# A change to a kernel

A Trainium2 kernel in raw Bass. Each change is traced through the code before it is run; then its result is given, and at the end why.

## The inputs

From the reference program:

~~~python
kernel_name = 'mk_conv_preact_d2_conv_nchw512_r2_ba38c7'
~~~

The reference program's inputs, by name, type and shape:

~~~text
x: float32 [4, 256, 32, 32]
L0_conv_ln_w: float32 [256]
L0_conv_ln_b: float32 [256]
L0_conv_q_w: float32 [256, 256]
L0_conv_k_w: float32 [256, 256]
L0_conv_v_w: float32 [256, 256]
L0_conv_o_w: float32 [256, 256]
L0_conv_W1: float32 [8, 32, 32]
L0_conv_b1: float32 [8, 1, 32]
L0_conv_ttt_ln_w: float32 [8, 32]
L0_conv_ttt_ln_b: float32 [8, 32]
L0_conv_lr_w: float32 [8, 1, 256]
L0_conv_lr_b: float32 [8, 1, 1]
L0_conv_tok_idx_delta: float32 [16]
L0_conv_post_w: float32 [256]
L0_conv_post_b: float32 [256]
L1_conv_W: float32 [256, 281]
L1_conv_bias: float32 [256]
~~~

## The kernel

This version passes the check below. Parts that the changes do not touch are left out, as marked.

~~~python
from contextlib import ExitStack
import numpy as np
import concourse.bass as bass
from concourse import mybir
F32 = mybir.dt.float32
ALU = mybir.AluOpType
ACT = mybir.ActivationFunctionType
AX = mybir.AxisListType
ds = bass.ds
P = 128
B, C, H, W_ = 4, 256, 32, 32
N = H * W_
NT = B * N
J = C // P
NH, HD, CS = 8, 32, 16
NC = N // CS
E = 2
BLK = 512
NBLK = NT // BLK
PER = N // BLK
GROUP = 8
KS = 5
S = KS * KS
PAD = KS // 2
RB = 4
NRB = H // RB
# ... lines 27 to 33 stand in the diff
def columns(widths):
    at, out = 0, {}
    for name, w in widths.items():
        out[name] = (at, w)
        at += w
# ... lines 39 to 41 left out
def build(nc, x, out, wq, wk, wv, wo, wlr, wx, ws, params, consts, rope):
    ctx = ExitStack()
    with ctx:
        def sb(name, shape):
            return ctx.enter_context(nc.sbuf_tensor(name, shape, F32))
        def sem(name):
            return ctx.enter_context(nc.semaphore(name))
        X = sb("X", [P, J, NT])
        KP = sb("KP", [P, J, NT])
        QP = sb("QP", [P, J, NT])
        KN = sb("KN", [P, J, NT])
        TT = sb("TT", [P, J, NT])
        par = sb("par", [P, NPARAM])
# ... lines 55 to 61 stand in the diff
        used = [0]
        def scol(n):
            used[0] += n
            assert used[0] <= 512
            return small[:, used[0] - n:used[0]]
# ... lines 67 to 73 stand in the diff
        b0 = scol(HD)
        stat = scol(J * B * 2 * 6)
        mv = scol(J * B * 2)
# ... lines 77 to 83 stand in the diff
                return v
            r = eng.alloc_register(f"count{len(counts)}")
            counts.append(r)
            eng.reg_mov(r, v)
            return eng.snap(r, min_val=1, max_val=1 << 12)
        class Carve:
            def __init__(self):
                self.at = 0
            def __call__(self, *dims):
# ... lines 93 to 97 left out
                    return v
                names = "abcdef"[:len(dims)]
                return v.rearrange(f"p ({' '.join(names)}) -> p {' '.join(names)}",
                                   **dict(zip(names, dims)))
# ... lines 102 to 107 stand in the diff
            return cst[0:rows, at + i:at + i + n]
        ident, mean_c, mean_g = ccol("ident"), ccol("mean_c"), ccol("mean_g")
        def group_norm(block, src, tag, extra_vector=None, extra_loads=None):
            s_bn, s_mv, s_g1, s_gc, s_dev, s_g2, s_var, s_sd, s_r, s_a = (
                sem(f"{tag}_{n}") for n in ("bn", "mv", "g1", "gc", "dev", "g2", "var", "sd", "r", "a"))
            s_in = [sem(f"{tag}_in{b}") for b in range(B)]
            s_par = sem(f"{tag}_par")
# ... lines 115 to 120 left out
            def _(dve):
                for b in range(B):
                    for j in range(J):
# ... lines 124 to 126 left out
                        for h in range(PER):
                            nc.vector.bn_stats(
                                st[:, PER * k + h, :],
                                src[:, j, b * N + h * BLK:b * N + (h + 1) * BLK]).then_inc(s_bn, 1)
# ... lines 131 to 135 left out
                nc.vector.tensor_copy(gm, PS[:, 0, 0:2 * B * J]).then_inc(s_gc, 1)
                dve.wait_ge(s_gc, 1)
                dve.wait_ge(s_mv, B * J)
                m2 = mv.rearrange("p (k t) -> p k t", t=2)
                g2 = gm.rearrange("p (k t) -> p k t", t=2)
                nc.vector.tensor_tensor(gdev, m2[:, :, 0], g2[:, :, 0], ALU.subtract).then_inc(s_dev, 1)
# ... lines 142 to 167 left out
        s_k0 = sem("s_k0")
# ... lines 169 to 174 left out
        with nc.Block() as block:
            s_d = sem("derive")
            def derive(dve, s_par):
# ... lines 178 to 183 left out
                nc.vector.tensor_scalar(neg_g, pcol("g", 0, E), -1.0, None, ALU.mult).then_inc(s_d, 1)
                nc.vector.tensor_tensor(bbg, pcol("bb", 0, E), pcol("g", 0, E), ALU.mult).then_inc(s_d, 1)
# ... lines 186 to 188 left out
                link(nc.vector.tensor_tensor(tok, ccol("inv_t"), pcol("delta", 0, CS), ALU.add))
# ... lines 190 to 195 left out
                link(nc.vector.tensor_scalar(upd_mask, ccol("emask"), tok[:, CS - 1:CS], -1.0,
                                             ALU.mult, ALU.mult))
                link(nc.vector.tensor_scalar(ones_blk[:, :], ccol("chunk_ones"), tok[:, CS - 1:CS], -1.0,
                                             ALU.mult, ALU.mult))
# ... lines 200 to 205 left out
                link(nc.vector.scalar_tensor_tensor(
                    b0, gdev[:, J:J + 1].broadcast_to([P, HD]), -1.0 / HD, pcol("b1_row", 0, HD),
                    ALU.mult, ALU.add))
            @block.gpsimd
# ... lines 210 to 216 stand in the diff
        sq = carve(J, BLK)
        sd = carve(BLK)
        kc, ksw = carve(2, BLK), carve(2, BLK)
        wkv = carve(J, 2 * C)
# ... lines 221 to 225 left out
        def layer_norm(tag, src, sq, sd, eps, w, b, scale):
            q = {n: sem(f"{tag}_{n}") for n in ("in", "mean", "xc", "sq", "var", "sd", "rs", "xh", "xn")}
# ... lines 228 to 244 left out
            def act_square(act, i, first):
                if not first:
                    act.wait_ge(q["var"], i + 0)
                for j in range(J):
                    act.wait_ge(s_k0, 2)
                    act.wait_ge(q["xc"], i * J + j + 1)
                    nc.scalar.activation(sq[:, j, :], tile(i, j), ACT.Square).then_inc(q["sq"], 1)
# ... lines 252 to 268 left out
                    nc.vector.tensor_tensor(tile(i, j), tile(i, j), sd, ALU.mult).then_inc(q["xh"], 1)
            def act_affine(act, i):
                for j in range(J):
                    act.wait_ge(s_k0, 2)
                    act.wait_ge(q["xh"], i * J + j + 1)
                    nc.scalar.activation(tile(i, j), tile(i, j), ACT.Identity, scale=pcol(w, j),
                                         bias=pcol(b, j)).then_inc(q["xn"], 1)
# ... lines 276 to 285 left out
        with nc.Block() as block:
# ... lines 287 to 344 left out
                def body(i, first, last):
                    pe.wait_ge(q1["xn"], i * J + J)
                    if not last:
                        pe_mean(pe, i + 1, False)
                    for m in range(3):
                        proj(i, m, first)
                    if not last:
                        pe_var(pe, i + 1, False)
                    for m in range(3, NPJ):
                        proj(i, m, first)
# ... lines 355 to 377 left out
                def body(i, first, last):
                    if not last:
                        dve_center(dve, i + 1)
                    for m in range(2):
                        rope_in(i, m, first)
                    if not last:
                        dve_scale(dve, i + 1)
                    for m in range(2, 2 * J):
                        rope_in(i, m, first)
                    if not first:
                        finish_target(i - 1)
# ... lines 389 to 398 left out
            def _(pool):
                def rope_out(i, m):
# ... lines 401 to 403 left out
                    done = value(pool, i * (2 * J) + (m + 1))
# ... lines 405 to 409 left out
                    nc.gpsimd.tensor_tensor(dst, ksw[:, t, :], kc[:, t, :], ALU.add).then_inc(s_rope, 1)
# ... lines 411 to 415 left out
            def _(act):
                def v_out(i, j):
                    act.wait_ge(s_proj, i * NPJ + 2 * J + j + 1)
                    nc.scalar.activation(TT[:, j, ds(i * BLK, BLK)], PS[:, 2 + 2 * J + j, :], ACT.Identity,
                                         scale=neg_g[:, j:j + 1], bias=bbg[:, j:j + 1]).then_inc(s_tt, 1)
                def lr_out(i):
                    act.wait_ge(s_proj, i * NPJ + NPJ)
                    nc.scalar.activation(X[0:NH, 0, ds(i * BLK, BLK)], PS[0:NH, 2, :], ACT.Identity,
                                         bias=pcol("lr_b", rows=NH)).then_inc(s_lr, 1)
# ... lines 425 to 428 left out
                def body(i, last):
                    if not last:
                        norm(i + 1, False)
                    for j in range(J):
                        v_out(i, j)
                    lr_out(i)
# ... lines 435 to 439 left out
                    act_a(act, i + 2)
                    body(i, False)
                body(NBLK - 2, False)
                body(NBLK - 1, True)
# ... lines 444 to 456 stand in the diff
                        tr = nc.tensor.transpose(PS[:, 0, (s * B + b) * NH:(s * B + b + 1) * NH],
                                                 X[0:NH, 0, b * N + s * P:b * N + (s + 1) * P],
                                                 ident[0:NH, 0:NH])
                tr.then_inc(s_tr, 1)
                pe.wait_ge(s_cp, 1)
                for n in range(8):
                    if n >= 2:
                        pe.wait_ge(s_mask, n - 1)
# ... lines 465 to 472 stand in the diff
                    dve.wait_ge(s_spread, n + 1)
                    if n:
                        dve.wait_ge(s_lrh, n)
                    nc.vector.tensor_tensor(
                        lrm.rearrange("p (k h) -> p k h", h=NH),
                        PS[:, 1 + n % 2, 0:256].rearrange("p (k h) -> p k h", h=NH),
                        ccol("headmask").unsqueeze(1).broadcast_to([P, 8 * B, NH]), ALU.mult).then_inc(s_mask, 1)
                    dve.wait_ge(s_mask, n + 1)
                    nc.vector.tensor_reduce(
                        lrh.rearrange("p (s n) b -> p s n b", n=8)[:, :, n, :],
                        lrm.rearrange("p (s b h) -> p s b h", b=B, h=NH), AX.X, ALU.add).then_inc(s_lrh, 1)
            @block.sync
            def _(sp):
                sp.wait_ge(s_tr, 1)
                for k in range(J):
                    for a2 in range(2):
                        for e in range(E):
                            a = 2 * k + a2
                            r = 2 * HD * a2 + HD * e
                            sp.dma_start(X[HD * a:HD * a + HD, e, :], QP[r:r + HD, k, :]).then_inc(s_qperm, 16)
# ... lines 493 to 564 stand in the diff
                            for e in range(E):
                                o = 2 * HD * a2 + HD * e
                                for b in range(B):
                                    nc.tensor.matmul(PS[o:o + HD, WB + k, b * HD:b * HD + HD],
                                                     KHX[p][HD * a:HD * a + HD, e, b, :],
                                                     GL[p][HD * a:HD * a + HD, b, :],
# ... lines 571 to 749 stand in the diff
                def out_store(c):
                    act.wait_ge(q["zt"], c + 1)
# ... lines 752 to 785 stand in the diff
                sp.wait_ge(s_qperm, 16 * 2 * J * E)
        carve = Carve()
        sq, sd = carve(J, BLK), carve(BLK)
        with nc.Block() as block:
            s_pre, s_wo, s_o, s_x1 = (sem(n) for n in ("pre", "wo", "o", "x1"))
            s_xr = [sem(f"xr{b}") for b in range(B)]
            def add_bias(act, i, j):
                act.wait_ge(s_pre, i * J + j + 1)
                return nc.scalar.activation(blk_of(TT[:, j, :], i), blk_of(TT[:, j, :], i), ACT.Identity,
                                            bias=pcol("bb", j))
            q2, ot, act_a, pe_mean, dve_center, act_square, pe_var, act_sd, dve_scale, act_affine = \
# ... lines 797 to 803 left out
            def _(pe):
                pe.wait_ge(s_wo, 16)
                def body(i, first, last):
                    pe.wait_ge(q2["xn"], i * J + J)
                    if not last:
                        pe_mean(pe, i + 1, False)
                    for m in range(J):
                        if m == J - 1 and not last:
                            pe_var(pe, i + 1, False)
                        if not first:
                            pe.wait_ge(s_x1, (i - 1) * J + m + 1)
                        for j in range(J):
                            mm = nc.tensor.matmul(PS[:, 2 + m, :], wsm[:, j, m * P:(m + 1) * P], ot(i, j),
                                                  start=(j == 0), stop=(j == J - 1))
                        mm.then_inc(s_o, 1)
# ... lines 819 to 867 left out
        NXP = J * XW * W_
        XP = [flat(KP)[:, s * NXP:(s + 1) * NXP].rearrange("p (j r x) -> p j r x", j=J, x=W_)
# ... lines 870 to 875 left out
        carve = Carve()
        DST, SRC = [], [G.rearrange("p (r w) -> p r w", w=RW * XW)]
        at = [flat(QP), NG]
        for k, (r, w, _, kept) in enumerate(STAGES):
# ... lines 880 to 896 left out
        with nc.Block() as block:
# ... lines 898 to 984 left out
                def body(b, first):
                    for k, (r, w, sh, kept) in enumerate(STAGES):
                        dve.wait_ge(s_tmp, b * NS + k + 1)
                        nc.vector.scalar_tensor_tensor(DST[k], SRC[k][:, :, 0:kept], ccol("shift_off", k, 1),
                                                       TMP[k], ALU.mult, ALU.add).then_inc(s_st, 1)
                    dve.wait_ge(s_st, b * NS + NS)
                    D = DST[-1].rearrange("p (a r) w -> p a (r w)", r=KS)
                    nc.vector.tensor_tensor(DSQ, D, D, ALU.mult).then_inc(s_dsq, 1)
                    dve.wait_ge(s_dsq, b + 1)
                    nc.vector.tensor_reduce(nrm, DSQ, AX.X, ALU.add).then_inc(s_dss, 1)
                    dve.wait_ge(s_dsd, b + 1)
                    nc.vector.reciprocal(nrm, nrm).then_inc(s_dr, 1)
                    dve.wait_ge(s_dr, b + 1)
                    if not first:
                        dve.wait_ge(s_dt, b + 0)
                    nc.vector.tensor_tensor(DN, D, nrm.unsqueeze(2).broadcast_to([P, NRB, S]), ALU.mult
                                            ).then_inc(s_dn, 1)
# ... lines 1002 to 1005 left out
            def _(act):
# ... lines 1007 to 1040 left out
                def relu(b, p, first):
                    if not first:
                        act.wait_ge(s_out[p], (b - p) * (CV * 8))
                    for k in range(CV):
                        h, o = divmod(k, J)
                        act.wait_ge(s_conv, b * CV + k + 1)
                        nc.scalar.activation(YB[p][:, k, :], PS[:, 6 + k % 2, :], ACT.Relu,
                                             bias=pcol("conv_b", o)).then_inc(s_relu, 1)
# ... lines 1049 to 1061 left out
                stages(B - 1)
                dt_copy(B - 1, False)
                relu(B - 1, 1, False)
def constants():
    p = np.arange(P)
# ... lines 1067 to 1072 stand in the diff
    c["emask"] = row_e[:, None] == np.arange(E)
    c["emask_k"] = ((p // HD) % E)[:, None] == np.arange(E)
    col_e, col_t = np.divmod(np.arange(E * CS), CS)
    c["causal"] = (row_e[:, None] == col_e) & (row_t[:, None] <= col_t)
    c["headmask"] = (row_head[:, None] == np.arange(NH)) / HD
# ... lines 1078 to 1086 left out
    rope = np.stack([np.tile(np.concatenate([cos, cos]), (P // HD, 1)),
                     np.tile(np.concatenate([-sin, sin]), (P // HD, 1))], 1)
# ... lines 1089 to 1130 left out
~~~

## The check

Each version is built for the chip and then run in the instruction-level simulator with its race detector on. The run must end, and the outputs must be finite and agree with the reference within bounds. A version can fail by a data race, a semaphore race, a deadlock, NaN or inf, wrong values, a read of memory that it has not written, or a refusal by the build. The simulator fills memory that was never written with NaN and refuses most reads of bytes that still belong to an earlier tile.

## Change 1, to the kernel above

~~~diff
--- before.py
+++ after.py
@@ -27,7 +27,7 @@
 RW = RB + 2 * PAD
 XW = W_ + 2 * PAD
 EPS_GN, EPS_LN, EPS_IN, EPS_NORM = 1e-5, 1e-5, 1e-6, 1e-6
-CONST = dict(ident=P, mean_c=P, mean_g=P, chunk_ones=P, emask=E, emask_k=E, causal=E * CS, headmask=NH, inv_t=CS,
+CONST = dict(ident=P, center_h=P, mean_c=P, mean_g=P, chunk_ones=P, emask=E, emask_k=E, causal=E * CS, headmask=NH, inv_t=CS,
              shift_on=7, shift_off=7, spread=8 * P)
 PARAM = dict(ln_w=J, ln_b=J, post_w=J, post_b=J, conv_b=J, g=E, bb=E, g_row=HD, b1_row=HD,
              delta=CS, lr_b=1, w1=J * HD)
@@ -55,7 +55,7 @@
         small = sb("small", [P, 512])
         lrh = sb("lrh", [P, NC, B])
         wsm = sb("wsm", [P, J, C])
-        work = sb("work", [P, 6720])
+        work = sb("work", [P, 7424])
         def pcol(name, i=0, n=1, rows=P):
             at = PARAM_AT[name][0] + i
             return par[0:rows, at:at + n]
@@ -67,7 +67,8 @@
         gn_a, gn_c = scol(B * J), scol(B * J)
         eps5, eps6 = scol(1), scol(1)
         neg_g, bbg = scol(E), scol(E)
-        g2row = scol(HD)
+        gpair = scol(2 * HD)
+        g2row = gpair[:, HD:2 * HD]
         amask = scol(E * CS)
         upd_mask = scol(E)
         w0 = scol(J * HD)
@@ -77,7 +78,7 @@
         gm = scol(J * B * 2)
         gdev = scol(J * B)
         tok = scol(CS)
-        neg_mean = scol(B)
+        one = scol(1)
         counts = []
         def value(eng, v):
             if isinstance(v, int):
@@ -102,6 +103,7 @@
         PS = ctx.enter_context(nc.psum_tensor("PS", [P, 8, BLK], F32))
         cst = sb("cst", [P, NCONST])
         ones_blk = sb("ones_blk", [P, P])
+        mask2 = sb("mask2", [P, B * 2 * E * CS])
         def ccol(name, i=0, n=None, rows=P):
             at, w = CONST_AT[name]
             n = w - i if n is None else n
@@ -210,7 +212,8 @@
             def _(pool):
                 pool.memset(eps5, EPS_GN).then_inc(s_k0, 1)
                 pool.memset(eps6, EPS_IN).then_inc(s_k0, 1)
-                pool.memset(neg_mean, -1.0 / HD).then_inc(s_k0, 1)
+                pool.memset(one, 1.0).then_inc(s_k0, 1)
+                pool.memset(gpair[:, 0:HD], 1.0).then_inc(s_k0, 1)
             group_norm(block, X, "gn1", derive, first_loads)
         carve = Carve()
         cosT, sinT = carve(N), carve(N)
@@ -444,13 +447,27 @@
         lrt = work[:, 0:NBLK * B * NH].rearrange("p (s b h) -> p s b h", s=8, b=B)
         lrm = work[:, 256:512]
         with nc.Block() as block:
-            s_sig, s_tr, s_cp, s_spread, s_mask, s_lrh, s_qperm = (
-                sem(n) for n in ("sig", "lr_tr", "lr_cp", "lr_spread", "lr_mask", "lr_h", "qperm"))
+            s_sig, s_tr, s_cp, s_spread, s_mask, s_lrh, s_qperm, s_ct, s_ctc = (
+                sem(n) for n in ("sig", "lr_tr", "lr_cp", "lr_spread", "lr_mask", "lr_h", "qperm", "center",
+                                 "centered"))
+            NCT = 4
             @block.scalar
             def _(act):
                 nc.scalar.activation(X[0:NH, 0, :], X[0:NH, 0, :], ACT.Sigmoid).then_inc(s_sig, 1)
+                for n in range(J * NBLK):
+                    act.wait_ge(s_ct, n + 1)
+                    nc.scalar.activation(TT[:, n % J, (n // J) * BLK:(n // J + 1) * BLK], PS[:, 3 + n % NCT, :],
+                                         ACT.Copy).then_inc(s_ctc, 1)
             @block.tensor
             def _(pe):
+                def center(n):
+                    if n >= NCT:
+                        pe.wait_ge(s_ctc, n - NCT + 1)
+                    nc.tensor.matmul(PS[:, 3 + n % NCT, :], ccol("center_h"),
+                                     TT[:, n % J, (n // J) * BLK:(n // J + 1) * BLK], start=True, stop=True
+                                     ).then_inc(s_ct, 1)
+                for n in range(NCT):
+                    center(n)
                 pe.wait_ge(s_sig, 1)
                 for b in range(B):
                     for s in range(8):
@@ -465,8 +482,16 @@
                     nc.tensor.matmul(PS[:, 1 + n % 2, 0:256], ccol("spread", n * P, P),
                                      lrt.rearrange("p s b h -> p (s b h)"), start=True, stop=True
                                      ).then_inc(s_spread, 1)
+                    if NCT + n < J * NBLK:
+                        center(NCT + n)
+                for n in range(NCT + 8, J * NBLK):
+                    center(n)
             @block.vector
             def _(dve):
+                m4 = mask2.rearrange("p (b s m) -> p b s m", b=B, s=2)
+                nc.vector.tensor_copy(m4[:, :, 0, :], amask.unsqueeze(1).broadcast_to([P, B, E * CS]))
+                nc.vector.tensor_copy(m4[:, :, 1, :].rearrange("p b (e t) -> p b e t", e=E),
+                                      upd_mask.unsqueeze(1).unsqueeze(3).broadcast_to([P, B, E, CS]))
                 dve.wait_ge(s_tr, 1)
                 nc.vector.tensor_copy(lrt.rearrange("p s b h -> p (s b h)"), PS[:, 0, 0:256]).then_inc(s_cp, 1)
                 for n in range(8):
@@ -493,72 +518,83 @@
         carve = Carve()
         KT2 = [carve(J * B, E, CS) for _ in range(2)]
         QT2 = [carve(J * B, E, CS) for _ in range(2)]
-        R = [carve(J, B, HD + CS) for _ in range(2)]
+        R = [carve(J, B, HD + 2 * CS) for _ in range(2)]
         TK = [carve(2, B, E, CS) for _ in range(2)]
         TKH = [carve(2, B, HD) for _ in range(2)]
         KHX = [carve(E, B, HD) for _ in range(2)]
-        AM = [carve(B, E, CS) for _ in range(2)]
+        S1 = [carve(B * 2, CS) for _ in range(2)]
+        AM = [carve(B, 2, E, CS) for _ in range(2)]
         Bs = [carve(B, HD) for _ in range(2)]
-        Z, SQ, XH, GR = (carve(B, HD) for _ in range(4))
+        ZP, XP = carve(2, B, HD), carve(2, B, HD)
+        SQ, Y0, Y1, YL, WX = (carve(B, HD) for _ in range(5))
         GL = [carve(B, HD) for _ in range(2)]
-        Y = carve(2, B, HD)
-        ZQ, SQQ, ZN, ZT = (carve(B, HD) for _ in range(4))
-        ss, sd1, rl, m12 = carve(B), carve(B), carve(B), carve(2, B)
-        sz, mx, mcor = carve(B), carve(B), carve(B)
+        ZQ = [carve(B, HD) for _ in range(2)]
+        SQQ, ZN, ZT = (carve(B, HD) for _ in range(3))
+        sz = carve(2 * B)
+        ss, sd1, rl, m2, m2r = (carve(B) for _ in range(5))
         ssq, sdq = carve(B), carve(B)
         def bc(v, n=HD):
             return v.unsqueeze(2).broadcast_to([P, v.shape[1], n])
-        def grow(v):
-            return v.unsqueeze(1).broadcast_to([P, B, HD])
         WB, BB, ZB, QB = 0, 2, (3, 4), (5, 6)
+        ZW = HD + 2 * CS
         with nc.Block() as block:
-            names = ("init wcopy bcopy kt2 qt2 qr stage tkh khx base qbase am z sq ss sd r xh y1 y yp m w v u "
-                     "rl gl upd attn sz mx mx2 mc mcor zq sqq ssq sdq rq zn zt ot").split()
+            names = ("init wcopy bcopy kt2 qt2 qr kr stage tkh khx base qbase corr s1 am z sq sz zc ss sd r xp "
+                     "y yl yp m mr w rl gl upd attn zq sqq ssq sdq rq zn zt ot").split()
             q = {n: sem(f"scan_{n}") for n in names}
             def chunk(t, c):
                 return t.rearrange("p j (b n) -> p (j b) n", b=B)[:, :, ds(c * CS, CS)]
+            def past(c, n):
+                return c >= n if isinstance(c, int) else n <= 2
+            def run_chunks(eng, body):
+                body(0, 0)
+                body(1, 1)
+                with eng.Fori(1, NC // 2 - 2) as pair:
+                    c = pair * 2
+                    body(c, 0)
+                    body(c + 1, 1)
+                for c in range(NC - 4, NC):
+                    body(c, c % 2)
+            is_last = lambda c: isinstance(c, int) and c == NC - 1
+            near_end = lambda c: isinstance(c, int) and c >= NC - 2
             @block.tensor
             def _(pe):
                 for k in range(J):
                     nc.tensor.matmul(PS[:, WB + k, 0:B * HD].rearrange("p (b d) -> p b d", b=B), ident,
-                                     grow(w0[:, k * HD:(k + 1) * HD]), start=True, stop=True,
-                                     skip_group_check=True)
+                                     w0[:, k * HD:(k + 1) * HD].unsqueeze(1).broadcast_to([P, B, HD]),
+                                     start=True, stop=True, skip_group_check=True)
                 nc.tensor.matmul(PS[:, BB, 0:B * HD].rearrange("p (b d) -> p b d", b=B), ident,
-                                 grow(b0), start=True, stop=True, skip_group_check=True).then_inc(q["init"], 1)
-                def body(c, p, early):
-                    last_but_one, now = value(pe, c - 1), value(pe, c + 1)
+                                 b0.unsqueeze(1).broadcast_to([P, B, HD]), start=True, stop=True,
+                                 skip_group_check=True).then_inc(q["init"], 1)
+                def add_b(bank, width, p):
+                    return nc.tensor.matmul(
+                        PS[:, bank, 0:B * width].rearrange("p (b n) -> p b n", b=B)[:, :, 0:HD], ident, Bs[p],
+                        start=False, stop=False, skip_group_check=True)
+                def base(n, p, ready, state):
                     pe.wait_ge(q["init"], 1)
-                    pe.wait_ge(q["kt2"], now)
-                    pe.wait_ge(q["qr"], c + 1)
-                    pe.wait_ge(q["wcopy"], c + 1)
-                    if not early:
-                        pe.wait_ge(q["am"], last_but_one)
+                    pe.wait_ge(q["kt2"], ready)
+                    pe.wait_ge(q["qr"], ready)
+                    pe.wait_ge(q["kr"], min(n + 1, NC - 1) if isinstance(n, int) else ready)
+                    pe.wait_ge(q["wcopy"], state)
+                    pe.wait_ge(q["bcopy"], state)
                     for b in range(B):
                         for k in range(J):
                             for a2 in range(2):
                                 r, a = 2 * HD * a2, 2 * k + a2
-                                mm = nc.tensor.matmul(
-                                    PS[HD * a:HD * a + HD, ZB[p], b * 48:b * 48 + 48],
+                                nc.tensor.matmul(
+                                    PS[HD * a:HD * a + HD, ZB[p], b * ZW:b * ZW + ZW],
                                     KT2[p][r:r + 64, k * B + b, :, :].rearrange("p e t -> p (e t)"),
-                                    R[p][r:r + 64, k, b, :], start=True, stop=True, skip_group_check=True)
-                    mm.then_inc(q["base"], 1)
-                    pe.wait_ge(q["init"], 1)
-                    pe.wait_ge(q["qt2"], now)
-                    if not early:
-                        pe.wait_ge(q["zq"], last_but_one)
-                    for b in range(B):
-                        for k in range(J):
-                            for a2 in range(2):
-                                r, a = 2 * HD * a2, 2 * k + a2
-                                mm = nc.tensor.matmul(
-                                    PS[HD * a:HD * a + HD, QB[p], b * HD:b * HD + HD],
-                                    QT2[p][r:r + 64, k * B + b, :, :].rearrange("p e t -> p (e t)"),
-                                    R[p][r:r + 64, k, b, 0:HD], start=(b == 0), stop=False,
+                                    R[p][r:r + 64, k, b, :], start=(b == 0), stop=False,
                                     skip_group_check=True)
-                    mm.then_inc(q["qbase"], 1)
-                    pe.wait_ge(q["init"], 1)
-                    pe.wait_ge(q["khx"], now)
-                    pe.wait_ge(q["gl"], now)
+                def grads(o, width, bank, p, part):
+                    for a in range(4):
+                        for b in range(B):
+                            mm = nc.tensor.matmul(PS[HD * a:HD * a + HD, bank, b * width:b * width + HD],
+                                                  AM[p][HD * a:HD * a + HD, b, part, :, :].rearrange(
+                                                      "p e t -> p (e t)"),
+                                                  GL[p][HD * a:HD * a + HD, b, :],
+                                                  start=False, stop=True, skip_group_check=True)
+                    return mm
+                def update(p):
                     for k in range(J):
                         for a2 in range(2):
                             a = 2 * k + a2
@@ -571,179 +607,210 @@
                                                      start=False, stop=True, skip_group_check=True)
                     nc.tensor.matmul(PS[:, BB, 0:B * HD], ones_blk[:, :], GL[p].rearrange("p b d -> p (b d)"),
                                      start=False, stop=True, skip_group_check=True).then_inc(q["upd"], 1)
+                def body(c, p):
+                    o = 1 - p
+                    done, now, nxt = value(pe, c), value(pe, c + 1), value(pe, c + 2)
+                    before = value(pe, c - 1) if past(c, 2) else None
+                    if past(c, 1):
+                        pe.wait_ge(q["init"], 1)
+                        pe.wait_ge(q["gl"], done)
+                        pe.wait_ge(q["am"], done)
+                        pe.wait_ge(q["s1"], now)
+                        grads(c, ZW, ZB[p], o, 1).then_inc(q["corr"], 1)
+                        pe.wait_ge(q["init"], 1)
+                        pe.wait_ge(q["khx"], done)
+                        update(o)
+                        grads(c, HD, QB[o], o, 0).then_inc(q["attn"], 1)
+                    else:
+                        base(0, 0, 1, 1)
+                        add_b(ZB[0], ZW, 0).then_inc(q["base"], 1)
+                    if not is_last(c):
+                        base(c + 1, o, nxt, now)
+                        add_b(ZB[o], ZW, p).then_inc(q["base"], 1)
                     pe.wait_ge(q["init"], 1)
-                    pe.wait_ge(q["am"], now)
-                    for a in range(4):
-                        for b in range(B):
-                            mm = nc.tensor.matmul(PS[HD * a:HD * a + HD, QB[p], b * HD:b * HD + HD],
-                                                  AM[p][HD * a:HD * a + HD, b, :, :].rearrange("p e t -> p (e t)"),
-                                                  GL[p][HD * a:HD * a + HD, b, :],
-                                                  start=False, stop=True, skip_group_check=True)
-                    mm.then_inc(q["attn"], 1)
-                body(0, 0, True)
-                body(1, 1, True)
-                with pe.Fori(1, NC // 2) as pair:
-                    c = pair * 2
-                    body(c, 0, False)
-                    body(c + 1, 1, False)
+                    pe.wait_ge(q["qt2"], now)
+                    pe.wait_ge(q["wcopy"], now)
+                    pe.wait_ge(q["bcopy"], now)
+                    if past(c, 2):
+                        pe.wait_ge(q["zq"], before)
+                    for b in range(B):
+                        for k in range(J):
+                            for a2 in range(2):
+                                r, a = 2 * HD * a2, 2 * k + a2
+                                nc.tensor.matmul(
+                                    PS[HD * a:HD * a + HD, QB[p], b * HD:b * HD + HD],
+                                    QT2[p][r:r + 64, k * B + b, :, :].rearrange("p e t -> p (e t)"),
+                                    R[o][r:r + 64, k, b, 0:HD], start=(b == 0), stop=False,
+                                    skip_group_check=True)
+                    add_b(QB[p], HD, p).then_inc(q["qbase"], 1)
+                run_chunks(pe, body)
+                pe.wait_ge(q["gl"], NC)
+                pe.wait_ge(q["am"], NC)
+                grads(NC, HD, QB[1], 1, 0).then_inc(q["attn"], 1)
             @block.vector
             def _(dve):
                 def rows_of(c, p):
                     dve.wait_ge(q["stage"], c + 1)
+                    if past(c, 2) and not (isinstance(c, int) and c == 2):
+                        dve.wait_ge(q["khx"], c - 1)
+                    elif past(c, 2):
+                        dve.wait_ge(q["khx"], 1)
                     nc.vector.transpose(TKH[p].rearrange("p s b d -> p (s b d)"),
                                         TK[p].rearrange("p s b e t -> p (s b e t)")).then_inc(q["tkh"], 1)
-                def out_rows(c, p):
-                    dve.wait_ge(q["attn"], c + 1)
-                    nc.vector.tensor_tensor(ZQ, PS[:, QB[p], 0:B * HD].rearrange("p (b d) -> p b d", b=B),
-                                            Bs[p], ALU.add).then_inc(q["zq"], 1)
-                def out_norm(c, first):
+                def out_var(c):
                     dve.wait_ge(q["sqq"], c + 1)
                     nc.vector.tensor_reduce(ssq, SQQ, AX.X, ALU.add).then_inc(q["ssq"], 1)
+                def out_r(c):
                     dve.wait_ge(q["sdq"], c + 1)
                     nc.vector.reciprocal(sdq, sdq).then_inc(q["rq"], 1)
-                    dve.wait_ge(q["rq"], c + 1)
-                    nc.vector.tensor_tensor(ZN, ZQ, bc(sdq), ALU.mult).then_inc(q["zn"], 1)
+                def out_turn(c):
                     dve.wait_ge(q["zn"], c + 1)
-                    if not first:
-                        dve.wait_ge(q["ot"], c + 0)
                     nc.vector.transpose(ZT.rearrange("p b d -> p (b d)"), ZN.rearrange("p b d -> p (b d)")
                                         ).then_inc(q["zt"], 1)
-                def body(c, p, first, last):
-                    T = TKH[p][:, 0, :, :]
-                    zb = PS[:, ZB[p], 0:B * 48].rearrange("p (b n) -> p b n", b=B)
-                    dve.wait_ge(q["base"], c + 1)
-                    dve.wait_ge(q["bcopy"], c + 1)
-                    nc.vector.tensor_tensor(Z, zb[:, :, 0:HD], Bs[p], ALU.add).then_inc(q["z"], 1)
-                    if not first:
-                        dve.wait_ge(q["attn"], c + 0)
-                    for e in range(E):
-                        a = nc.vector.scalar_tensor_tensor(
-                            AM[p][:, :, e, :], zb[:, :, HD:HD + CS], 1.0,
-                            amask[:, e * CS:(e + 1) * CS].unsqueeze(1).broadcast_to([P, B, CS]),
-                            ALU.add, ALU.mult)
-                    a.then_inc(q["am"], 1)
+                def body(c, p):
+                    zb = PS[:, ZB[p], 0:B * ZW].rearrange("p (b n) -> p b n", b=B)[:, :, 0:HD]
+                    flat2 = lambda v: v.rearrange("p s b d -> p (s b) d")
+                    if past(c, 1):
+                        dve.wait_ge(q["corr"], c + 0)
+                    else:
+                        dve.wait_ge(q["s1"], 1)
+                    nc.vector.tensor_tensor(ZP, zb.unsqueeze(1).broadcast_to([P, 2, B, HD]),
+                                            gpair.rearrange("p (s d) -> p s d", s=2).unsqueeze(2).broadcast_to(
+                                                [P, 2, B, HD]), ALU.mult).then_inc(q["z"], 1)
                     dve.wait_ge(q["z"], c + 1)
-                    if not first:
-                        dve.wait_ge(q["mx"], c + 0)
-                    nc.vector.tensor_reduce(sz, Z, AX.X, ALU.add).then_inc(q["sz"], 1)
+                    nc.vector.tensor_reduce(sz, flat2(ZP), AX.X, ALU.add).then_inc(q["sz"], 1)
                     dve.wait_ge(q["sq"], c + 1)
                     nc.vector.tensor_reduce(ss, SQ, AX.X, ALU.add).then_inc(q["ss"], 1)
-                    if not first:
-                        out_rows(c - 1, 1 - p)
+                    dve.wait_ge(q["sz"], c + 1)
+                    nc.vector.scalar_tensor_tensor(
+                        flat2(ZP), sz.unsqueeze(2).broadcast_to([P, 2 * B, HD]), -1.0 / HD, flat2(ZP),
+                        ALU.mult, ALU.add).then_inc(q["zc"], 1)
                     dve.wait_ge(q["sd"], c + 1)
                     nc.vector.reciprocal(sd1, sd1).then_inc(q["r"], 1)
                     dve.wait_ge(q["r"], c + 1)
-                    nc.vector.tensor_tensor(XH, Z, bc(sd1), ALU.mult).then_inc(q["xh"], 1)
-                    dve.wait_ge(q["xh"], c + 1)
-                    nc.vector.tensor_tensor(GR, XH, grow(g2row), ALU.mult).then_inc(q["y1"], 1)
-                    dve.wait_ge(q["y1"], c + 1)
-                    nc.vector.tensor_tensor(Y[:, 0, :, :], GR, T, ALU.add).then_inc(q["y"], 1)
+                    dve.wait_ge(q["zc"], c + 1)
+                    nc.vector.tensor_tensor(XP, ZP, sd1.unsqueeze(1).unsqueeze(3).broadcast_to([P, 2, B, HD]),
+                                            ALU.mult).then_inc(q["xp"], 1)
+                    dve.wait_ge(q["xp"], c + 1)
+                    nc.vector.tensor_tensor(Y0, XP[:, 1, :, :], TKH[p][:, 0, :, :], ALU.add).then_inc(q["y"], 1)
                     dve.wait_ge(q["y"], c + 1)
-                    nc.vector.tensor_tensor(Y[:, 1, :, :], Y[:, 0, :, :], XH, ALU.mult).then_inc(q["yp"], 1)
+                    nc.vector.tensor_tensor(Y1, Y0, XP[:, 0, :, :], ALU.mult).then_inc(q["yp"], 1)
                     dve.wait_ge(q["yp"], c + 1)
-                    nc.vector.tensor_reduce(m12, Y, AX.X, ALU.add).then_inc(q["m"], 1)
+                    nc.vector.tensor_reduce(m2, Y1, AX.X, ALU.add).then_inc(q["m"], 1)
                     dve.wait_ge(q["m"], c + 1)
-                    nc.vector.scalar_tensor_tensor(GR, XH, -1.0 / HD, bc(m12[:, 1, :]), ALU.mult, ALU.mult
-                                                   ).then_inc(q["w"], 1)
+                    dve.wait_ge(q["rl"], c + 1)
+                    nc.vector.scalar_tensor_tensor(m2r, m2, -1.0 / HD, rl, ALU.mult, ALU.mult
+                                                   ).then_inc(q["mr"], 1)
+                    dve.wait_ge(q["mr"], c + 1)
+                    nc.vector.tensor_tensor(WX, XP[:, 0, :, :], bc(m2r), ALU.mult).then_inc(q["w"], 1)
                     dve.wait_ge(q["w"], c + 1)
-                    nc.vector.tensor_tensor(GR, GR, Y[:, 0, :, :], ALU.add).then_inc(q["v"], 1)
-                    dve.wait_ge(q["v"], c + 1)
-                    dve.wait_ge(q["mcor"], c + 1)
-                    nc.vector.scalar_tensor_tensor(GR, bc(m12[:, 0, :]), -1.0 / HD, GR, ALU.mult, ALU.add
-                                                   ).then_inc(q["u"], 1)
-                    dve.wait_ge(q["u"], c + 1)
-                    nc.vector.tensor_tensor(GL[p], GR, bc(rl), ALU.mult).then_inc(q["gl"], 1)
-                    if not last:
+                    dve.wait_ge(q["yl"], c + 1)
+                    nc.vector.tensor_tensor(GL[p], WX, YL, ALU.add).then_inc(q["gl"], 1)
+                    if past(c, 2):
+                        out_turn(c - 2)
+                    if past(c, 1):
+                        out_var(c - 1)
+                    if not is_last(c):
                         rows_of(c + 1, 1 - p)
-                    if not first:
-                        out_norm(c - 1, early_out(c))
-                early_out = lambda c: isinstance(c, int) and c == 1
+                    if past(c, 1):
+                        out_r(c - 1)
                 rows_of(0, 0)
-                body(0, 0, True, False)
-                body(1, 1, False, False)
-                with dve.Fori(1, NC // 2 - 1) as pair:
-                    c = pair * 2
-                    body(c, 0, False, False)
-                    body(c + 1, 1, False, False)
-                body(NC - 2, 0, False, False)
-                body(NC - 1, 1, False, True)
-                out_rows(NC - 1, 1)
-                out_norm(NC - 1, False)
+                run_chunks(dve, body)
+                out_turn(NC - 2)
+                out_var(NC - 1)
+                out_r(NC - 1)
+                out_turn(NC - 1)
             @block.gpsimd
             def _(pool):
-                def prepare(c, p, early):
-                    if not early:
-                        pool.wait_ge(q["qbase"], c - 1)
+                def prepare(c, p):
+                    if past(c, 2):
+                        pool.wait_ge(q["base"], c - 1)
                     nc.gpsimd.tensor_tensor(
                         KT2[p], chunk(KP, c).unsqueeze(2).broadcast_to([P, J * B, E, CS]),
                         ccol("emask_k").unsqueeze(1).unsqueeze(3).broadcast_to([P, J * B, E, CS]),
                         ALU.mult).then_inc(q["kt2"], 1)
                     nc.gpsimd.tensor_copy(R[p].rearrange("p k b n -> p (k b) n")[:, :, HD:HD + CS],
                                           chunk(QP, c)).then_inc(q["qr"], 1)
-                    if not early:
+                    if past(c, 2):
                         pool.wait_ge(q["tkh"], c - 1)
                     nc.gpsimd.tensor_copy(TK[p][:, 0, :, :, :].rearrange("p b e t -> p e b t"),
                                           TT.rearrange("p e (b n) -> p e b n", b=B)[:, :, :, ds(c * CS, CS)])
                     nc.gpsimd.tensor_copy(TK[p][:, 1, :, :, :].rearrange("p b e t -> p e b t"),
                                           KN.rearrange("p e (b n) -> p e b n", b=B)[:, :, :, ds(c * CS, CS)]
                                           ).then_inc(q["stage"], 1)
-                def khx(c, p, early):
+                def khx(c, p):
                     pool.wait_ge(q["tkh"], c + 1)
-                    if not early:
+                    if past(c, 2):
                         pool.wait_ge(q["upd"], c - 1)
                     nc.gpsimd.tensor_tensor(
                         KHX[p], TKH[p][:, 1, :, :].unsqueeze(1).broadcast_to([P, E, B, HD]),
                         upd_mask.unsqueeze(2).unsqueeze(3).broadcast_to([P, E, B, HD]), ALU.mult
                     ).then_inc(q["khx"], 1)
-                def body(c, p, first, last, early):
-                    khx(c, p, early)
+                def masks(c, p):
+                    pool.wait_ge(q["s1"], c + 1)
+                    if past(c, 2):
+                        pool.wait_ge(q["attn"], c - 1)
+                    nc.gpsimd.tensor_tensor(
+                        AM[p].rearrange("p b s e t -> p (b s) e t"),
+                        S1[p].unsqueeze(2).broadcast_to([P, 2 * B, E, CS]),
+                        mask2.rearrange("p (k e t) -> p k e t", e=E, t=CS), ALU.mult).then_inc(q["am"], 1)
+                def out_norm(c, p):
+                    pool.wait_ge(q["rq"], c + 1)
+                    nc.gpsimd.tensor_tensor(ZN, ZQ[p], bc(sdq), ALU.mult).then_inc(q["zn"], 1)
+                def body(c, p):
+                    if not near_end(c):
+                        prepare(c + 2, p)
+                    if past(c, 2):
+                        out_norm(c - 2, p)
                     pool.wait_ge(q["r"], c + 1)
-                    if not first:
-                        pool.wait_ge(q["gl"], c + 0)
                     nc.gpsimd.tensor_tensor(rl, sd1, lrh[:, ds(c, 1), :].squeeze(1), ALU.mult
                                             ).then_inc(q["rl"], 1)
-                    pool.wait_ge(q["sz"], c + 1)
-                    nc.gpsimd.tensor_tensor(mx, sz, sd1, ALU.mult).then_inc(q["mx"], 1)
-                    pool.wait_ge(q["mx"], c + 1)
-                    nc.gpsimd.tensor_tensor(mx, mx, neg_mean, ALU.mult).then_inc(q["mx2"], 1)
-                    pool.wait_ge(q["mx2"], c + 1)
-                    pool.wait_ge(q["m"], c + 1)
-                    nc.gpsimd.tensor_tensor(mcor, mx, m12[:, 1, :], ALU.mult).then_inc(q["mc"], 1)
-                    pool.wait_ge(q["mc"], c + 1)
-                    nc.gpsimd.tensor_tensor(m12[:, 0, :], mcor, m12[:, 0, :], ALU.add).then_inc(q["mcor"], 1)
-                    if not first:
-                        pool.wait_ge(q["zq"], c + 0)
-                        nc.gpsimd.tensor_tensor(SQQ, ZQ, ZQ, ALU.mult).then_inc(q["sqq"], 1)
-                    if not last:
-                        prepare(c + 2, p, False)
-                prepare(0, 0, True)
-                prepare(1, 1, True)
-                body(0, 0, True, False, True)
-                body(1, 1, False, False, True)
-                with pool.Fori(1, NC // 2 - 1) as pair:
-                    c = pair * 2
-                    body(c, 0, False, False, False)
-                    body(c + 1, 1, False, False, False)
-                body(NC - 2, 0, False, True, False)
-                body(NC - 1, 1, False, True, False)
-                pool.wait_ge(q["zq"], NC)
-                nc.gpsimd.tensor_tensor(SQQ, ZQ, ZQ, ALU.mult).then_inc(q["sqq"], 1)
+                    pool.wait_ge(q["rl"], c + 1)
+                    pool.wait_ge(q["y"], c + 1)
+                    nc.gpsimd.tensor_tensor(YL, Y0, bc(rl), ALU.mult).then_inc(q["yl"], 1)
+                    khx(c, p)
+                    if not is_last(c):
+                        masks(c + 1, 1 - p)
+                prepare(0, 0)
+                prepare(1, 1)
+                masks(0, 0)
+                run_chunks(pool, body)
+                out_norm(NC - 2, 0)
+                out_norm(NC - 1, 1)
             @block.scalar
             def _(act):
                 wb = PS[:, WB:WB + J, 0:B * HD].rearrange("p k (b d) -> p k b d", b=B)
-                def state(c, p):
+                def state_w(p):
                     for k in range(J):
                         w = nc.scalar.activation(R[p][:, k, :, 0:HD], wb[:, k, :, :], ACT.Copy)
-                    w.then_inc(q["wcopy"], 1)
+                    return w
+                def state_b(p):
                     nc.scalar.activation(Bs[p], PS[:, BB, 0:B * HD].rearrange("p (b d) -> p b d", b=B),
                                          ACT.Copy).then_inc(q["bcopy"], 1)
-                def qt2(c, p, early):
-                    if not early:
+                def next_k(c, p):
+                    if past(c, 2):
+                        act.wait_ge(q["base"], c - 1)
+                    nc.scalar.activation(R[p].rearrange("p k b n -> p (k b) n")[:, :, HD + CS:ZW],
+                                         chunk(KP, c + 1), ACT.Copy).then_inc(q["kr"], 1)
+                def qt2(c, p):
+                    if past(c, 2):
                         act.wait_ge(q["qbase"], c - 1)
                     for e in range(E):
                         a = nc.scalar.activation(QT2[p][:, :, e, :], chunk(QP, c), ACT.Copy,
                                                  scale=ccol("emask_k", e, 1))
                     a.then_inc(q["qt2"], 1)
+                def products(c, p):
+                    act.wait_ge(q["base"], c + 1)
+                    nc.scalar.activation(
+                        S1[p].rearrange("p (b s) t -> p b (s t)", b=B),
+                        PS[:, ZB[p], 0:B * ZW].rearrange("p (b n) -> p b n", b=B)[:, :, HD:ZW],
+                        ACT.Identity, bias=one).then_inc(q["s1"], 1)
+                def out_copy(c, p):
+                    act.wait_ge(q["attn"], c + 1)
+                    nc.scalar.activation(ZQ[p], PS[:, QB[p], 0:B * HD].rearrange("p (b d) -> p b d", b=B),
+                                         ACT.Copy).then_inc(q["zq"], 1)
+                    act.wait_ge(q["zq"], c + 1)
+                    nc.scalar.activation(SQQ, ZQ[p], ACT.Square).then_inc(q["sqq"], 1)
                 def out_sd(c):
                     act.wait_ge(q["ssq"], c + 1)
                     nc.scalar.activation(sdq, ssq, ACT.Sqrt, bias=eps6, scale=1.0 / HD).then_inc(q["sdq"], 1)
@@ -752,34 +819,37 @@
                     nc.scalar.activation(
                         TT.rearrange("p e (b n) -> p e b n", b=B)[:, :, :, ds(c * CS, CS)],
                         ZT.rearrange("p b (e t) -> p e b t", e=E), ACT.Copy).then_inc(q["ot"], 1)
-                def body(c, p, first, last):
+                def body(c, p):
                     act.wait_ge(q["z"], c + 1)
-                    nc.scalar.activation(SQ, Z, ACT.Square).then_inc(q["sq"], 1)
+                    nc.scalar.activation(SQ, ZP[:, 0, :, :], ACT.Square).then_inc(q["sq"], 1)
                     act.wait_ge(q["ss"], c + 1)
                     nc.scalar.activation(sd1, ss, ACT.Sqrt, bias=eps6, scale=1.0 / HD).then_inc(q["sd"], 1)
-                    if not last:
-                        qt2(c + 1, 1 - p, early_q(c))
-                    if not last:
-                        act.wait_ge(q["upd"], c + 1)
-                        if not first:
-                            act.wait_ge(q["zq"], c + 0)
-                        state(c + 1, 1 - p)
-                    if not first:
+                    if past(c, 1):
+                        act.wait_ge(q["upd"], c + 0)
+                        state_w(1 - p).then_inc(q["wcopy"], 1)
+                        state_b(p)
+                        out_copy(c - 1, 1 - p)
+                    if not is_last(c):
+                        products(c + 1, 1 - p)
+                        qt2(c + 1, 1 - p)
+                    if not isinstance(c, int) or c + 3 < NC:
+                        next_k(c + 2, p)
+                    if past(c, 1):
                         out_sd(c - 1)
-                        out_store(c - 1)
-                early_q = lambda c: isinstance(c, int) and c == 0
+                    if past(c, 2):
+                        out_store(c - 2)
+                next_k(0, 0)
+                next_k(1, 1)
                 act.wait_ge(q["init"], 1)
-                state(0, 0)
-                qt2(0, 0, True)
-                body(0, 0, True, False)
-                body(1, 1, False, False)
-                with act.Fori(1, NC // 2 - 1) as pair:
-                    c = pair * 2
-                    body(c, 0, False, False)
-                    body(c + 1, 1, False, False)
-                body(NC - 2, 0, False, False)
-                body(NC - 1, 1, False, True)
+                state_w(0)
+                state_w(1).then_inc(q["wcopy"], 1)
+                state_b(0)
+                products(0, 0)
+                qt2(0, 0)
+                run_chunks(act, body)
+                out_copy(NC - 1, 1)
                 out_sd(NC - 1)
+                out_store(NC - 2)
                 out_store(NC - 1)
             @block.sync
             def _(sp):
@@ -1067,6 +1137,7 @@
     row_e, row_t, row_head = (p // CS) % E, p % CS, 4 * ((p // CS) % E) + p // HD
     c = {}
     c["ident"] = np.eye(P)
+    c["center_h"] = np.eye(P) - (p[:, None] // HD == p[None, :] // HD) / HD
     c["mean_c"] = np.full((P, P), 1.0 / C)
     c["mean_g"] = (p[:, None] // GROUP == p[None, :] // GROUP) / GROUP
     c["chunk_ones"] = p[:, None] // CS == p[None, :] // CS
~~~

### Trace

**Step 1. Hunks in order.**
- `CONST` gains `center_h=P`; `work` grows from 6720 to 7424; `small` gains `gpair` (`g2row` becomes its upper half) and `one` replaces `neg_mean`; `mask2` is a new tensor.
- The pool block memsets `one` and `gpair[:, 0:HD]`; `s_k0` now ends at 4.
- The lr block centres `TT` in place through banks 3..6, with `s_ct`/`s_ctc`, and fills `mask2`.
- The scan has new carve tensors, new semaphores and `run_chunks`. PE starts chunk c+1 from the old state and corrects it. ACT takes over `ZQ`, `S1` and the next-K copy; Pool takes `YL`, `AM` and `ZN`; out stages trail by one or two chunks.
- `constants` gains `center_h`.

**Step 2. Space.** Bytes per partition: five big tensors 163840, `par` about 636, `small` 2048, `lrh` 1024, `wsm` 2048, `work` 29696, `cst` 1738*4 = 6952, `ones_blk` 512, `mask2` 1024. The printed total is 207780, against about 212992 usable. The scan carve: KT2 and QT2 1024, R 1024, TK, TKH and KHX 1536, S1 256, AM 512, Bs 256, ZP/XP 512, five rows 640, GL and ZQ 512, three rows 384, scalars 36. That is 6692 of 7424. `small` uses about 369 of 512 columns. All fit.

**Step 3. lr block.** `center(n)` reads a TT block into bank 3+n%4. ACT waits `s_ct >= n+1` and copies back over the same block; for n >= 4 PE waits `s_ctc >= n-3`. For n = 4 this is 1, the copy of n = 0 out of bank 3. For n = 15 it is 12, the copy of n = 11 out of bank 6. Transposes use bank 0 and spreads banks 1 and 2. ACT runs the sigmoid before its copies, so `pe.wait_ge(s_sig, 1)` cannot cycle. The mean is over 32 partitions of one head, matching TT's layout before the 32x32 transpose.

**Step 4. PE state and counts.** Does `base(c+1, o, nxt, now)` find its operands? `wcopy` reaches 1 at the start and c+1 in ACT's body c, after `upd >= c`, into R[1-p] = R[o]. `bcopy` follows with Bs[p]. `kr` is 2 after the prologue and c+3 after body c; `base` asks for c+2, and at n = 63 for min(64, 63) = 63, which `next_k(62)` in body 60 supplies. At c = 0: kt2 1 then 2, qr the same, all from the prologue. In loop bodies, c = 2..59, then 60..63 unrolled. The indices hold. Chunk 63's K columns are stale but finite, and its part 1 mask is never multiplied.

**Step 5. PSUM.** Base uses `start=(b == 0)` per quadrant; the PSUM page of the Trainium skill says this clears the whole bank by quadrant, so b = 1..3 overwrite and `add_b` accumulates. Is ZB read while written? ACT `products(c)` reads ZB[p] and PE waits `s1 >= c+1` before `corr`; DVE waits `corr >= c` (for c = 0, `s1 >= 1`). PE rewrites ZB[o] in body c after `gl >= c`, later than z(c-1). QB[p] is rewritten after `zq >= c-1`. WB and BB are updated in body c+1 after base(c+1) waited for both copies. No bank conflict emerges.

**Step 6. Mathematics and operand shapes.** S1 is K·Q+1 and K·K_next+1 by `bias=one`; part 0 uses `amask`, part 1 `upd_mask`, agreeing with the KHX and `ones_blk` updates. GL = rl*(Y0 - XH*m2/HD) with both factors centred equals the old expression. Operands have at most three free dimensions; Pool reads only SBUF; DVE reads one PSUM tensor.

**Step 7. Cycle search, c = 1.** PE waits gl 1, am 1, s1 2 and khx 1, all made in body 0. ACT waits z 2 (after corr 1), ss 2, upd 1 and attn 1, then base 3, which needs wcopy 2 and bcopy 2, already posted. DVE `out_var(0)` needs sqq 1 from ACT body 1, and `out_r(0)` needs sdq 1 after it. Pool's `out_norm(0)` in body 2 needs rq 1. It progresses, and the tail likewise.

**Step 8. Reused single buffers.**
- `sdq`: `out_sd(c-1)` waits ssq(c-1), which follows `out_turn(c-2)` and hence zn(c-2). Ordered.
- `ZN`: `out_norm(c-2)` waits rq >= c-1, after `out_turn(c-3)` on DVE. Ordered.
- `ZQ[o]`: ACT's z wait lies behind DVE's zn wait of the preceding body. Ordered.
- `SQQ`, `ssq`, `rl`, `YL`, `Y0`: each closed by the next sq, sdq, r or yl wait.

**Step 9. `ZT`.** The removed lines include `dve.wait_ge(q["ot"], c + 0)`, formerly before the transpose into ZT. ZT is a single buffer. No printed line of the new scan waits on `ot` between `out_store` and the next `out_turn`. What replaces it in the loop? `out_store(c-3)` ends ACT body c-1; DVE body c waits `sq >= c+1`, an ACT instruction behind that store, before `out_turn(c-2)`. The Vector and Scalar queues are strict FIFO, by the PSUM page, so a middle trip such as c = 30 is ordered.

**Step 10. The tail of `ZT`.** ACT's body 63 ends `out_sd(62)`, then `out_store(61)`, which reads ZT. DVE's body 63 ends `out_r(62)`, which waits sdq >= 63, the increment of `out_sd(62)`. Then `out_turn(NC - 2)` waits zn >= 63 and writes ZT. Pool's `out_norm(62)` waits only rq >= 63. Every edge into this write comes from `out_sd(62)`, which stands before `out_store(61)` in ACT's queue; the last sq wait was met earlier still. So ACT's read of ZT for chunk 61 and DVE's write for chunk 62 have no order.

The same recurs: ACT runs `out_copy(63)`, `out_sd(63)`, `out_store(62)`. DVE's `out_turn(63)` is released through sdq 64, rq 64 and zn 64, none behind `out_store(62)`. In time, ACT probably begins its copy first, so values may survive, but nothing enforces it.

**Step 11. Remaining places.** `gpair` and `one` are written in the first block and read blocks later. `s_k0 >= 2` is still met by the first two Pool memsets; lines 169 to 174 are left out. PE's register values double per loop body; the Trainium skill does not give the register limit.

**Step 12. Weighing.** The one fault found is the unordered ZT pair at the scan's tail, twice, with no semaphore path between ACT's store and DVE's next transpose. It is structural on every schedule, although the timing is likely to look benign. The race detector should report it. A data race is the forecast.

Verdict before the run: it fails with a data race (chance of passing: 13 in 100).

### Result

The version failed with a data race.

~~~text
RaceCondition: Single-core race (core 0)
WRITE(work) without proper synchronization with prior op READ(work) which is Activation instruction #926, but this WRITE is only synchronized with Activation instructions through #925.
Prior Instruction I-2690 : ACT Activation wait:S[scan_zt]>=62 out=[dt.float32@TT_set+976:[[8192, 128], [1024, 8], [1, 16]]] in=[dt.float32@work_set+6528:[[7424, 128], [16, 2], [32, 4], [1, 16]], 0, 1, 0] func=ActivationFunctionType.Copy  update:S[scan_ot]++1
Current Instruction I-2256 : DVE StreamTranspose wait:S[scan_zn]>=63 out=[dt.float32@work_set+6528:[[7424, 128], [1, 128]]] in=[dt.float32@work_set+6400:[[7424, 128], [1, 128]]]  update:S[scan_zt]++1
~~~

## Trying a fix

Step 10 found this: Activation #926, I-2690 (`scan_zt` >= 62), is `out_store(61)` reading ZT; I-2256 (`scan_zn` >= 63) is `out_turn(NC - 2)` overwriting it, synchronized only through #925. The removed `ot` wait must return before both tail transposes, at NC - 2 and NC - 1.

~~~diff
--- before.py
+++ after.py
@@ -717,7 +717,9 @@
                 rows_of(0, 0)
                 run_chunks(dve, body)
+                dve.wait_ge(q["ot"], NC - 2)
                 out_turn(NC - 2)
                 out_var(NC - 1)
                 out_r(NC - 1)
+                dve.wait_ge(q["ot"], NC - 1)
                 out_turn(NC - 1)
             @block.gpsimd
~~~

`ot` reaches 62 with `out_store(61)`, which needs only zt 62 from DVE body 63, and 63 with `out_store(62)`, whose predecessor `out_sd(63)` needs the earlier `out_var(63)`. Neither wait closes a cycle, and all increments come from ACT in order. Space is unchanged. Since the race stopped the run near its end, a wrong value or a later fault may still be hidden, notably in the centring algebra, which rests partly on left-out lines. A pass is likelier. Chance of passing: 85 in 100.

The patched version passed the check.

The run confirms that the two `ot` waits order both tail writes to `ZT`, and that no later fault showed; no run tested the second wait alone, and the patched version was not run on a chip. The patch cures the fault and keeps the change, giving up only possible overlap of the tail's stores with the next transposes.

Two statements of the forecast need correcting. `out_store(61)` "needs only zt 62 from DVE body 63" is false: it stands behind `out_sd(62)`, which needs `ssq` 63 from that body too. "Near its end" fits the scan only, for the output projection and convolution blocks follow.

## Why change 1 failed

Where the last reader of a buffer and its next writer run on different engines, the reuse needs a semaphore path from the one to the other; an increment on the reader's engine from an earlier instruction does not cover the read. The big-picture page of the Trainium skill says that engines synchronise only through semaphores. Before the change, `dve.wait_ge(q["ot"], c + 0)` gave that path at every reuse, the tail included. On a chip, wrong values could therefore be stored, though the timing may hide it.

The trace in hindsight. Step 10 decided it, with the reported pair and its second instance one chunk later. Step 9 rightly shows why the loop is covered. The failing run reported only the first pair; the second follows from the code, and the patched version guards it too.

Step 8 has a link that holds in the loop but not at the tail: "`ZQ[o]`: ACT's z wait lies behind DVE's zn wait of the preceding body." In the loop `out_copy(c - 1, 1 - p)` overwrites the buffer of chunk c-3, whose `zn` >= c-2 DVE awaits in body c-1, before z of body c. For the tail's `out_copy(NC - 1, 1)` the z wait of body 63 lies after `zn` 61 only; the order comes from `out_sd(62)`, whose `ssq` >= 63 follows `out_turn(61)` and its `zn` 62. The same step's list of waits names none that closes `SQQ`: ACT's `z` wait does so in the loop, and the `ssq` 63 wait at the tail.

Step 7 is false in saying that PE's waits at c = 1 are "all made in body 0": `am` 1 comes from `masks(0, 0)` in Pool's prologue, which changes nothing in its conclusion.

To carry over. When a wait is dropped because a later instruction on the other engine carries the order round a loop, check the unrolled tail, where that carrier no longer runs, for every buffer it protected.
